# A change to a kernel

A Trainium2 kernel in raw Bass. Each change is traced through the code before it is run; then its result is given, and at the end why.

## The inputs

From the reference program:

~~~python
kernel_name = 'mk_decoder_postln_d1_seqx_r4_22a964'
~~~

The reference program's inputs, by name, type and shape:

~~~text
x: float32 [32, 256, 256]
ctx_1024: float32 [32, 120, 256]
L0_attn_latent_w: float32 [256, 72]
L0_attn_latent_b: float32 [72]
L0_attn_Wd_w: float32 [16, 256, 72]
L0_attn_Wd_b: float32 [16, 72]
L0_attn_out_w: float32 [1152, 256]
L0_attn_out_b: float32 [256]
L0_xattn_Wq: float32 [256, 16, 64]
L0_xattn_Wk: float32 [256, 16, 64]
L0_xattn_Wv: float32 [256, 16, 64]
L0_xattn_Wo: float32 [16, 64, 256]
L0_ffn_gate_w: float32 [16, 256]
L0_ffn_Wg: float32 [16, 512, 256]
L0_ffn_Wu: float32 [16, 512, 256]
L0_ffn_Wd: float32 [16, 256, 512]
L0_ffn_Ws_g: float32 [512, 256]
L0_ffn_Ws_u: float32 [512, 256]
L0_ffn_Ws_d: float32 [256, 512]
~~~

## The kernel

This version passes the check below. Parts that the changes do not touch are left out, as marked.

~~~python
from collections import namedtuple
from contextlib import ExitStack
import numpy as np
import concourse.bass as bass
from concourse import mybir
F32 = mybir.dt.float32
F32R = mybir.dt.float32r
U32 = mybir.dt.uint32
ALU = mybir.AluOpType
ACT = mybir.ActivationFunctionType
AXIS = mybir.AxisListType
P = 128
B, T, C = 32, 256, 256
H, L = 16, 72
S, DH = 120, 64
E, F = 16, 512
CAP = int(T * 2.0 / E)
KC = C // P
TT = T // P
# ... lines 20 to 24 left out
FT = F // P
GB = P // E
NG = B // GB
REST = 2 * L - P
# ... lines 29 to 32 left out
EPS = 1e-5
# ... lines 34 to 36 left out
Later = namedtuple("Later", "own base")
def need(eng, sem, count):
    if not isinstance(count, int) or count > 0:
        if isinstance(sem, Later):
            eng.wait_ge(sem.own, sem.base + count)
        else:
            eng.wait_ge(sem, count)
def need_alone(eng, sem, count, spare):
    need(eng, sem, count)
    if not isinstance(count, int) or count > 0:
        eng.sem_inc(spare, 1)
def upto(J, g, per=1, more=0):
    return J * (BODY * per) + (per * (g + 1) + more)
def upto_seq(J, b, per=1, more=0):
    return J * (SEQS * per) + (per * (b + 1) + more)
def upto_pair(J, pr, per=1, more=0):
    return J * (SEQS // 2 * per) + (per * (pr + 1) + more)
def upto_two(J, b, per=1, more=0):
    return J * (2 * per) + (per * (b + 1) + more)
# ... lines 56 to 61 left out
def two_exists(J, b):
    return not isinstance(J, int) or 0 <= 2 * J + b < B
def over_bodies(eng, body, first, end, after, begin=0):
    for J in range(begin, first):
# ... lines 66 to 69 left out
    for J in range(end, after):
        body(J)
def three(pe, out, stat_hi, stat_lo, mov_hi, mov_lo, start, stop):
    pe.matmul(out, stat_hi, mov_hi, start=start, stop=False, skip_group_check=True)
    pe.matmul(out, stat_hi, mov_lo, start=False, stop=False, skip_group_check=True)
    return pe.matmul(out, stat_lo, mov_hi, start=False, stop=stop, skip_group_check=True)
# ... lines 76 to 80 left out
class Alloc:
# ... lines 82 to 85 left out
    def sb(self, name, shape, dt=F32):
        return self.ctx.enter_context(self.nc.sbuf_tensor(f"{self.tag}_{name}", shape, dt))
# ... lines 88 to 95 left out
def f32(ap):
    return ap.bitcast(F32)
# ... lines 98 to 102 left out
SA_GROUPS = SA_BODY // (2 * NP)
GROUP = 2 * NP
GROUPS = B // 2
def upto_slot(J, g, per=1, more=0):
    return J * (SA_BODY * per) + (per * (g + 1) + more)
def upto_group(J, c, per=1, more=0):
    return J * (SA_GROUPS * per) + (per * (c + 1) + more)
def upto_row(J, c, i, per=1, more=0):
    return J * (2 * SA_GROUPS * per) + (per * (2 * c + i + 1) + more)
def upto_tile(J, t, per=1, more=0):
# ... lines 113 to 128 left out
TILE_MOVES = [sum(moves(piece) for piece in pieces(j)) for j in range(QT)]
def moved(J, t):
    later, t = divmod(t, SA_GROUPS * QT)
    own = [n for k, n in enumerate(TILE_MOVES * SA_GROUPS) if k % 2 == t % 2]
# ... lines 133 to 149 left out
        self.x_in, self.c_in = [al.sem(f"x_in{i}") for i in range(2)], al.sem("c_in")
        self.x1_out = [al.sem(f"x1_out{i}") for i in range(2)]
        self.o_mm, self.o_read = al.sem("sa_o_mm"), al.sem("sa_o_read")
    def flat(self, n):
        return [part[:].rearrange("p k n -> p (k n)") for part in self.w[CROSS[n]]]
def self_attention(nc, al, bank, ident, cross, d):
# ... lines 156 to 171 left out
    with ExitStack() as first:
        first.enter_context(nc.sbuf_tensor("sa_between", [P, (RING + 4) * 2 * 3 * P - 2 * KC * DIRECT * P], F32))
# ... lines 174 to 178 left out
        first.enter_context(nc.sbuf_tensor("sa_below", [P, 4 * RING * T + 2 * TT * C - used], F32))
# ... lines 180 to 183 left out
    x_res = al.sb("x_res", [P, 2, TT, C])
    res = al.sb("res", [P, 2, TT, C])
    x1 = al.sb("x1", [P, 2, TT, C])
    al.sb("behind", [P, 2 * H * C - 4 * RING * T - 3 * 2 * TT * C])
    obias, half = al.sb("obias", [P, C]), al.sb("half", [P, TT])
    stats, meanvar = al.sb("stats", [P, 2, TT, 6]), al.sb("meanvar", [P, 2, TT, 2])
    var_eps, rstd = al.sb("var_eps", [P, 2, TT]), al.sb("rstd", [P, 2, TT])
# ... lines 191 to 205 left out
    xT_in = al.sem("xT_in")
    res_in = [al.sem(f"res_in{i}") for i in range(2)]
    x1_out, o_mm, o_read = cross.x1_out, cross.o_mm, cross.o_read
# ... lines 209 to 220 left out
    st_done, mv_done, ve_done, rstd_done, x1_done = (
        al.sem("st_done"), al.sem("mv_done"), al.sem("ve_done"), al.sem("rstd_done"), al.sem("x1_done"))
    spare_dve, spare_pool, spare_sp = cross.spare["dve"], cross.spare["pool"], cross.spare["sp"]
# ... lines 224 to 238 left out
    READ, STATS, RSTD, X1 = (LAST + OL + 1, LAST + OL + 2), (GROUP + 14, 2 * GROUP + 2), (GROUP + 15, 2 * GROUP + 3), (2 * GROUP + 2, 2 * GROUP + 5)
# ... lines 240 to 258 left out
    def sync(sp):
# ... lines 260 to 272 left out
        for to, name in ((lbias, "lbias"), (hbias, "hbias"), (qbias, "qbias")):
# ... lines 274 to 314 left out
        def slot(J, m):
# ... lines 316 to 334 left out
            if t is not None and group_exists(J, c):
# ... lines 336 to 338 left out
                for h, lo, end, row in pieces(j):
# ... lines 340 to 348 left out
                    if lo < REST:
                        to = min(end, REST)
# ... lines 351 to 727 left out
    done = {"const": Later(const, 8), "xT_in": Later(xT_in, 32 * GROUPS), "res_in": [Later(res_in[i], 16 * GROUPS) for i in range(2)],
# ... lines 729 to 735 left out
def cross_attention(nc, al, bank, ident, weight_of, token_of, first, cross, d):
    al.sb("cross", [P, len(CROSS) * 2 * KC * H * DH])
# ... lines 738 to 753 left out
    half = al.sb("half", [P, TT])
# ... lines 755 to 763 left out
    x_res, res = al.sb("x_res", [P, TT, C]), al.sb("res", [P, TT, C])
    stats, meanvar = al.sb("stats", [P, TT, 6]), al.sb("meanvar", [P, TT, 2])
    var_eps, rstd = al.sb("var_eps", [P, TT]), al.sb("rstd", [P, TT])
# ... lines 767 to 778 left out
    x_in, c_in, res_in = cross.x_in, cross.c_in, al.sem("res_in")
    x2_out, x2T_out, o_mm, o_read, col_done = first.x2_out, first.x2T_out, first.o_mm, first.o_read, first.col_done
# ... lines 781 to 789 left out
    st_done, mv_done, ve_done, rstd_done, x2_done = (
        al.sem("st_done"), al.sem("mv_done"), al.sem("ve_done"), al.sem("rstd_done"), al.sem("x2_done"))
# ... lines 792 to 796 left out
    spare_dve, spare_pool, spare_act, spare_pe, spare_sp = (first.spare[n] for n in ("dve", "pool", "act", "pe", "sp"))
# ... lines 798 to 1038 left out
    def scalar(act):
        def slot(J, m):
# ... lines 1041 to 1051 left out
            if isinstance(J, int) and J == 0 and m == GATE_SPLIT:
                act.wait_ge(gate_in, 16)
                act.activation(gate[:, :, 0], gate_raw[:], ACT.Copy).then_inc(gatehi_done, 1)
            if m % NP in (1, 2) and seq_exists(J, m // NP):
                b, n = m // NP, m % NP - 1
                if isinstance(J, int) and J == 0 and m == 1:
                    act.wait_ge(cross.o_mm, B * NP)
# ... lines 1059 to 1066 left out
            if step_exists(J, g):
# ... lines 1068 to 1070 left out
                act.activation(q_hi[:, r], qk_bank(J, g)[:, 0:T], ACT.Copy).then_inc(qhi_done, 1)
# ... lines 1072 to 1080 left out
            if step_exists(J, g):
# ... lines 1082 to 1084 left out
                act.activation(c_hi[:, r], CX[:, 0:T], ACT.Copy).then_inc(cxhi_done, 1)
            g = m - TL
            if step_exists(J, g):
# ... lines 1088 to 1090 left out
                act.activation(pT_hi[:, r].rearrange("s h t -> s (h t)"), TR[0:S, :], ACT.Copy).then_inc(pThi_done, 1)
            if m % NP == X2T % NP and seq_exists(J, (m - X2T) // NP):
# ... lines 1093 to 1096 left out
                act.activation(x2T[:, 0].rearrange("p k t -> p (k t)"), XT[:], ACT.Copy).then_inc(x2Thi_done, 1)
            if m % NP == GATE % NP and seq_exists(J, (m - GATE) // NP):
# ... lines 1099 to 1101 left out
                act.activation(logits_T[:], GATE_T, ACT.Copy).then_inc(gT_done, 1)
# ... lines 1103 to 1116 left out
            if isinstance(J, int) and J == BODIES and m in W0_HI:
# ... lines 1118 to 1120 left out
                act.activation(first.hi[:, at], first.raw[:, at], ACT.Copy).then_inc(first.hi_done, 1)
            if isinstance(J, int) and J == BODIES and m in W1_HI:
# ... lines 1123 to 1126 left out
                act.activation(first.next_hi[:, at], first.next_raw[:, at], ACT.Copy).then_inc(first.hi_done, 1)
        return slot
    def vector(dve):
        def slot(J, m):
            if m % (2 * NP) == 0 and seq_exists(J, m // NP):
                need(dve, chi_done, upto_pair(J, m // (2 * NP)))
                dve.tensor_tensor(cT_lo[:], cT_raw[:], f32(cT_hi[:]), ALU.subtract).then_inc(clo_done, 1)
            if m % NP == 0 and seq_exists(J, m // NP):
                b = m // NP
                need(dve, xThi_done, upto_seq(J, b))
                dve.tensor_tensor(xT_lo[:, b % 2].rearrange("p k t -> p (k t)"), XT[:],
                                  f32(xT_hi[:, b % 2].rearrange("p k t -> p (k t)")), ALU.subtract).then_inc(xTlo_done, 1)
            if isinstance(J, int) and J == 0 and m == GATE_SPLIT:
                dve.wait_ge(gatehi_done, 1)
                dve.tensor_tensor(gate[:, :, 1], gate_raw[:], f32(gate[:, :, 0]), ALU.subtract).then_inc(gate_done, 1)
            if m % NP in (1, 2) and seq_exists(J, m // NP):
                b, n = m // NP, m % NP - 1
                if isinstance(J, int) and J == 0 and m == 1:
                    dve.wait_ge(cross.o_mm, B * NP)
# ... lines 1146 to 1151 left out
            if m % NP == NORM % NP and seq_exists(J, (m - NORM) // NP):
# ... lines 1153 to 1155 left out
                dve.tensor_tensor(res[:].rearrange("p t c -> p (t c)"), O[:, 0:TT * C],
                                  x_res[:].rearrange("p t c -> p (t c)"), ALU.add).then_inc(o_read, 1)
# ... lines 1158 to 1169 left out
            if step_exists(J, g):
# ... lines 1171 to 1174 left out
                dve.tensor_tensor(q_lo[:, r], qk_bank(J, g)[:, 0:T], f32(q_hi[:, r]), ALU.subtract).then_inc(qlo_done, 1)
# ... lines 1176 to 1182 left out
            if step_exists(J, g):
                r = g % RING
                need(dve, cxhi_done, upto(J, g))
                dve.tensor_tensor(c_lo[:, r], CX[:, 0:T], f32(c_hi[:, r]), ALU.subtract).then_inc(cxlo_done, 1)
            g = m - TL
            if step_exists(J, g):
                r = g % RING
                need(dve, pThi_done, upto(J, g))
                dve.tensor_tensor(pT_lo[:, r].rearrange("s h t -> s (h t)"), TR[0:S, :],
                                  f32(pT_hi[:, r].rearrange("s h t -> s (h t)")), ALU.subtract).then_inc(pTlo_done, 1)
# ... lines 1193 to 1200 left out
            if m % NP == NORM % NP and seq_exists(J, (m - NORM) // NP):
                b = (m - NORM) // NP
                need(dve, o_read, upto_seq(J, b))
                for t in range(TT):
                    dve.bn_stats(stats[:, t], res[:, t]).then_inc(st_done, 1)
                need_alone(dve, st_done, upto_seq(J, b, TT), spare_dve)
                for t in range(TT):
                    dve.bn_aggr(meanvar[:, t], stats[:, t]).then_inc(mv_done, 1)
                need(dve, mv_done, upto_seq(J, b, TT))
                dve.tensor_scalar(var_eps[:], meanvar[:, :, 1], EPS, None, ALU.add).then_inc(ve_done, 1)
            if m % NP == X2T % NP and seq_exists(J, (m - X2T) // NP):
                b = (m - X2T) // NP
                need(dve, x2Thi_done, upto_seq(J, b))
                dve.tensor_tensor(x2T[:, 1].rearrange("p k t -> p (k t)"), XT[:],
                                  f32(x2T[:, 0].rearrange("p k t -> p (k t)")), ALU.subtract).then_inc(x2Tlo_done, 1)
            if m % NP == (GATE + 1) % NP and seq_exists(J, (m - GATE - 1) // NP):
# ... lines 1217 to 1220 left out
                dve.tensor_reduce(logits[:, b % SEQS], LOGITS.rearrange("p (t h e) -> p t e h", h=2, e=E), AXIS.X,
                                  ALU.add).then_inc(g_done, 1)
            u = group_at(J, m, SOFT)
            if u is not None:
# ... lines 1225 to 1228 left out
                dve.tensor_tensor(ex[:], rows_of, bc(best[:]), ALU.subtract).then_inc(soft, 1)
            u = group_at(J, m, SOFT + 1)
            if u is not None:
                need(dve, soft_exp, J + (u + 1))
                dve.tensor_reduce(rows_total[:], ex[:], AXIS.X, ALU.add).then_inc(soft, 1)
# ... lines 1234 to 1273 left out
            if isinstance(J, int) and J == BODIES and m in W0_HI:
# ... lines 1275 to 1277 left out
                dve.tensor_tensor(first.lo[:, at], first.raw[:, at], f32(first.hi[:, at]), ALU.subtract).then_inc(first.lo_done, 1)
            if isinstance(J, int) and J == BODIES and m == W1_DOWN:
                dve.wait_ge(first.hi_done, 6)
                dve.tensor_tensor(first.next_lo[:, WD], first.next_raw[:, WD], f32(first.next_hi[:, WD]),
                                  ALU.subtract).then_inc(first.lo_done, 1)
        return slot
    return Engines(sync, gpsimd, tensor, scalar, vector)
CHUNK = 512
CHUNKS = B * CAP // CHUNK
XBODY = 2 * CHUNKS
# ... lines 1288 to 1327 left out
class FirstExpert:
    def __init__(self, al):
        with ExitStack() as lent:
# ... lines 1331 to 1334 left out
            lent.enter_context(al.nc.sbuf_tensor("first_between", [P, 2 * N_W], F32))
            self.next_hi, self.next_lo = (lent.enter_context(al.nc.sbuf_tensor(f"next_w_{n}", [P, N_W], F32R)) for n in ("hi", "lo"))
        self.x_in = [al.sem(f"first_x_in{i}") for i in range(2)]
# ... lines 1338 to 1341 left out
        self.o_mm, self.o_read, self.col_done = al.sem("ca_o_mm"), al.sem("ca_o_read"), al.sem("col_done")
class ExpertWeights:
    def __init__(self, al, first):
# ... lines 1345 to 1348 left out
        shared = [(n, [P, k, KC * F // k]) for n, k in (("sg", KC), ("su", KC), ("sd", FT))]
# ... lines 1350 to 1353 left out
        self.shared = list(zip(raw, hi, lo))
# ... lines 1355 to 1359 left out
def experts(al, bank, ident, weight_of, token_of, ahead, first, done, d):
# ... lines 1361 to 1365 left out
    act_g = al.sb("act_g", [P, 2, CHUNK])
    hid = al.sb("hid", [P, 2, CHUNK])
    h_hi, h_lo = al.split("h", [P, 2, FT, CHUNK])
    out = al.sb("out", [P, 2, CHUNK // P, C])
    x_in = first.x_in
    added = [al.sem(f"added{i}") for i in range(2)]
    xhi_done, xlo_done = done["qhi_done"], done["ylo_done"]
    tokens_done, to_tokens_done, x_tr = done["x1_done"], done["xres_done"], done["s_mm"]
    spare_pool, spare_act, spare_dve = (first.spare[n] for n in ("pool", "act", "dve"))
    g_mm, u_mm, gelu_done, hid_done = done["pv_mm"], al.sem("u_mm"), done["yhi_done"], al.sem("hid_done")
    hhi_done, hlo_done = al.sem("hhi_done"), al.sem("hlo_done")
    d_mm, act_out, dve_out = done["p_tr"], al.sem("act_out"), al.sem("dve_out")
    DB, GB, UB = bank[2:4], bank[4:6], bank[6:8]
    def xt_bank(J, n):
        return DB if isinstance(J, int) and J == 0 and n < 2 else bank[0:2]
# ... lines 1381 to 1387 stand in the diff
    y = al.sb("y", [P, 2, TT, C])
# ... lines 1389 to 1395 stand in the diff
    SGL, SDL, SNL = 0, 1, 2
    FP = FT // 2
# ... lines 1398 to 1403 stand in the diff
        return not isinstance(J, int) or 0 <= XBODY * J + n < E * CHUNKS
    def added_by(J, n):
        return J * (8 * XBODY * TILES) + 16 * TILES * (n // 2 + 1)
    def of_chunk(J, n):
        if isinstance(J, int) and 0 <= XBODY * J + n < XBODY:
            return (XBODY * J + n) % 2, (XBODY * J + n) // 2
        return n // CHUNKS % 2, n % CHUNKS
    def expert_at(J, n):
        if isinstance(J, int) and 0 <= XBODY * J + n < XBODY:
            return (XBODY * J + n) % 2
# ... lines 1414 to 1418 left out
    GL, DL = 1, 2
# ... lines 1420 to 1430 left out
    def sync(sp):
        def part(J, n, f):
            if f == 0:
                e = n // CHUNKS
                if exists(J, n) and n % CHUNKS == 0 and not (isinstance(J, int) and J == 0):
# ... lines 1436 to 1440 left out
                    if isinstance(J, int) and J == 1:
                        for k, (at, name, inner) in enumerate(((WG, "eg", F), (WU, "eu", F), (WD, "ed", C))):
                            sp.wait_ge(hid_done, FT * e + k + 1)
# ... lines 1444 to 1447 left out
                if isinstance(J, int) and J == 1 and n == 2:
                    sp.wait_ge(first.o_mm, B * NP)
                    for k, ((raw, _, _), name) in enumerate(zip(ahead.shared, ("sg", "su", "sd"))):
                        sp.wait_ge(hid_done, 2 * FT + k + 1)
                        sp.dma_start(raw[:], d[name].rearrange("(k p) n -> p k n", p=P)).then_inc(ahead.shared_in, 16)
        def shared_body(J):
            for i in range(2):
                if two_exists(J, i):
                    need(sp, su_mm, upto_two(J, i - 2, FP))
                    sp.dma_start(f32(sx[:, i].rearrange("p h k t -> p (h k t)")), d["x2T"][J * 2 + i]).then_inc(sx_in[i].own, 16)
                if two_exists(J, i - 2):
# ... lines 1459 to 1477 stand in the diff
            if f != ROWS:
                return
            i, (e, c), new = n % 2, of_chunk(J, n), n % CHUNKS == 0 and not (isinstance(J, int) and J == 0)
            if exists(J, n):
                if new:
                    need_alone(pool, x_tr, n_of(J, (e - 1) * CHUNKS - 1), spare_pool)
                    pool.tensor_copy(tokens[:, e], token_of[:, J * 2 + e]).then_inc(tokens_done.own, 1)
                    need_alone(pool, tokens_done, J * 2 + (e - 1), spare_pool)
                if not (isinstance(J, int) and J == 0 and n < 2):
# ... lines 1487 to 1492 left out
                    for t in range(TILES):
                        j = c * TILES + t
                        pool.indirect_dma_start(x_raw[:, i, t], None, d["x2"].rearrange("b t c -> (b t) c"),
                                                bass.IndirectOffsetOnAxis(ap=of[:, j:j + 1], axis=0)).then_inc(x_in[i], 16)
            m = n - XBODY
            if exists(J, m):
                e, c = of_chunk(J, m)
                new = n % CHUNKS == 0 and not (isinstance(J, int) and J == 1)
                if new:
                    for k in range(2):
                        need_alone(pool, added[k], added_by(J, m - 2 + k), spare_pool)
                    pool.tensor_copy(to_tokens[:, e], token_of[:, J * 2 + (e - 2)]).then_inc(to_tokens_done.own, 1)
                    need_alone(pool, to_tokens_done, J * 2 + (e - 3), spare_pool)
# ... lines 1506 to 1508 left out
                need_alone(pool, added[1 - i], added_by(J, m - 1), spare_pool)
                need_alone(pool, act_out, n_of(J, m), spare_pool)
                need_alone(pool, dve_out, n_of(J, m), spare_pool)
                of = token_of[:, e] if isinstance(J, int) and J == 1 else to_tokens[:, e]
                for t in range(TILES):
                    j = c * TILES + t
                    pool.indirect_dma_start(d["acc"].rearrange("b t c -> (b t) c"),
                                            bass.IndirectOffsetOnAxis(ap=of[:, j:j + 1], axis=0), out[:, i, t], None,
# ... lines 1517 to 1523 stand in the diff
            pool.memset(half[:], -0.5).then_inc(const.own, 1)
            need(pool, const, 1)
            over_bodies(pool, shared_body, 2, B // 2, B // 2 + 2)
        return part, shared
    def tensor(pe):
        def split_done(J, n, part):
            e, _ = of_chunk(J, n)
            if isinstance(J, int) and J * XBODY + n < XBODY:
# ... lines 1532 to 1537 left out
        def part(J, m, f):
            n = m - GL
            if exists(J, n) and f < FT:
# ... lines 1541 to 1544 left out
                if isinstance(J, int) and J == 0 and n == 0 and f == 1:
                    pe.wait_ge(first.o_read, B)
                wg, wu = [(weights(w_hi, e, part, F), weights(w_lo, e, part, F)) for part in (WG, WU)]
                fs = slice(f * P, f * P + P)
                need(pe, gelu_done, n_of(J, n, FT, f - FT - 1))
                for k in range(KC):
                    mm = three(pe, GB[f % 2][:], wg[0][:, k, fs], wg[1][:, k, fs], x_hi[:, i, k], x_lo[:, i, k],
                               k == 0, k == KC - 1)
                mm.then_inc(g_mm.own, 1)
                need(pe, hid_done, n_of(J, n, FT, f - FT - 1))
                for k in range(KC):
                    mm = three(pe, UB[f % 2][:], wu[0][:, k, fs], wu[1][:, k, fs], x_hi[:, i, k], x_lo[:, i, k],
                               k == 0, k == KC - 1)
                mm.then_inc(u_mm, 1)
            if f == ROWS:
                rows(J, m)
# ... lines 1561 to 1566 stand in the diff
                i = n % 2
                if isinstance(J, int) and J == 0 and n == 2:
                    pe.wait_ge(first.col_done, BODIES)
                need(pe, x_in[i], J * (8 * XBODY * TILES) + 16 * TILES * (n // 2 + 1))
                need(pe, xlo_done, n_of(J, n - 1))
                for k in range(KC):
                    for t in range(TILES):
                        mm = pe.transpose(xt_bank(J, n)[k][:, t * P:t * P + P], x_raw[:, i, t, k * P:k * P + P], ident[:])
                mm.then_inc(x_tr.own, 1)
        def down_half(n, second):
            if exists(0, n):
# ... lines 1578 to 1585 left out
                for f in range(FT // 2, FT) if second else range(FT // 2):
                    need(pe, hlo_done, n_of(0, n, FT, f - FT + 1))
                    for t in range(CHUNK // P):
                        ts = slice(t * P, t * P + P)
                        to = DB[t // 2][:, (t % 2) * C:(t % 2) * C + C]
                        mm = three(pe, to, h_hi[:, i, f, ts], h_lo[:, i, f, ts], wd[0][:, f], wd[1][:, f],
                                   f == 0 and t % 2 == 0, f == FT - 1)
                        if f == FT - 1 and t % 2:
                            mm.then_inc(d_mm.own, 1)
        def down(J, n):
            if exists(J, n):
                i, (e, _) = n % 2, of_chunk(J, n)
                split_done(J, n, 1)
                need(pe, hlo_done, n_of(J, n, FT))
                need(pe, act_out, n_of(J, n - 1))
                need(pe, dve_out, n_of(J, n - 1))
                wd = weights(w_hi, e, WD, C), weights(w_lo, e, WD, C)
                for t in range(CHUNK // P):
                    ts = slice(t * P, t * P + P)
                    to = DB[t // 2][:, (t % 2) * C:(t % 2) * C + C]
                    for f in range(FT):
# ... lines 1607 to 1631 stand in the diff
                    if starts(J, b):
                        pe.wait_ge(act_out, ALL)
                    if starts(J, b, 1):
                        pe.wait_ge(dve_out, ALL)
                    need(pe, shlo_done, upto_two(J, b, FP))
                    need(pe, o_read, upto_two(J, b - 2))
                    for t in range(TT):
                        ts = slice(t * P, t * P + P)
# ... lines 1640 to 1646 stand in the diff
    def scalar(act):
        def split(J, e, part):
            at = PARTS[part]
            if part == 0:
                need(act, w_in[e], J * 48 + 48)
                need(act, u_mm, n_of(J, last_use(J, e), FT))
            need(act, d_mm, n_of(J, last_use(J, e) if part else last_use(J, e) - 1, 2))
            act.activation(w_hi[e][:, at], w_raw[e][:, at], ACT.Copy).then_inc(whi_done, 1)
        def part(J, m, f):
# ... lines 1656 to 1660 left out
            if exists(J, n):
                i = n % 2
                if f == 0:
                    need(act, d_mm, n_of(J, n - 2, 2))
                if f < FT:
                    need(act, g_mm, n_of(J, n, FT, f - FT + 1))
                    need(act, hid_done, n_of(J, n, FT, f - FT - 1))
                    act.activation(act_g[:, f % 2], GB[f % 2][:], ACT.Gelu).then_inc(gelu_done.own, 1)
                if 0 < f <= FT:
                    need(act, hid_done, n_of(J, n, FT, f - FT))
                    act.activation(h_hi[:, i, f - 1], hid[:, (f - 1) % 2], ACT.Copy).then_inc(hhi_done, 1)
            if f == ROWS:
                if isinstance(J, int) and J == 1 and m == 3:
                    act.wait_ge(ahead.shared_in, 48)
                    for raw, hi, _ in ahead.shared:
# ... lines 1676 to 1681 stand in the diff
        def rows(J, n):
            if exists(J, n):
                i = n % 2
                need(act, x_tr, n_of(J, n))
                need(act, u_mm, n_of(J, n - 2, FT))
                for k in range(KC):
                    ins = act.activation(x_hi[:, i, k], xt_bank(J, n)[k][:], ACT.Copy)
                ins.then_inc(xhi_done.own, 1)
        def evict(J, n):
            if exists(J, n):
                i, (_, c) = n % 2, of_chunk(J, n)
                if isinstance(J, int) and J == 0 and n == 0:
                    act.wait_ge(first.col_done, BODIES)
                need(act, added[i], added_by(J, n - 2))
                need_alone(act, d_mm, n_of(J, n, 2, -1), spare_act)
                for t in range(2):
                    j = c * TILES + t
# ... lines 1699 to 1724 stand in the diff
    def vector(dve):
        def split(J, e, part):
            at = PARTS[part]
            need(dve, whi_done, split_by(J, e, part))
            dve.tensor_tensor(w_lo[e][:, at], w_raw[e][:, at], f32(w_hi[e][:, at]), ALU.subtract).then_inc(wlo_done, 1)
        def part(J, m, f):
            if f == 0 and splits(J, m):
# ... lines 1732 to 1735 left out
            if exists(J, n):
                i = n % 2
                if f < FT:
                    need(dve, u_mm, n_of(J, n, FT, f - FT + 1))
                    need(dve, gelu_done, n_of(J, n, FT, f - FT + 1))
                    need(dve, hhi_done, n_of(J, n, FT, f - FT - 1))
                    need(dve, hlo_done, n_of(J, n, FT, f - FT - 1))
                    dve.tensor_tensor(hid[:, f % 2], act_g[:, f % 2], UB[f % 2][:], ALU.mult).then_inc(hid_done, 1)
                if 0 < f <= FT:
                    need(dve, hhi_done, n_of(J, n, FT, f - FT))
                    dve.tensor_tensor(h_lo[:, i, f - 1], hid[:, (f - 1) % 2], f32(h_hi[:, i, f - 1]),
                                      ALU.subtract).then_inc(hlo_done, 1)
            if f == ROWS:
                if isinstance(J, int) and J == 1 and m == 3:
                    for k, (raw, hi, lo) in enumerate(ahead.shared):
                        dve.wait_ge(ahead.shared_hi, k + 1)
# ... lines 1752 to 1757 stand in the diff
        def rows(J, n):
            if exists(J, n):
                i = n % 2
                need(dve, xhi_done, n_of(J, n))
                for k in range(KC):
                    ins = dve.tensor_tensor(x_lo[:, i, k], xt_bank(J, n)[k][:], f32(x_hi[:, i, k]), ALU.subtract)
                ins.then_inc(xlo_done.own, 1)
        def evict(J, n):
            if exists(J, n):
                i, (_, c) = n % 2, of_chunk(J, n)
                if isinstance(J, int) and J == 0 and n == 0:
                    dve.wait_ge(first.col_done, BODIES)
                need(dve, added[i], added_by(J, n - 2))
                need_alone(dve, d_mm, n_of(J, n, 2), spare_dve)
                for t in range(2, TILES):
                    j = c * TILES + t
# ... lines 1774 to 1788 stand in the diff
                    need_alone(dve, st_done, upto_two(J, b, TT), spare_dve)
                    for t in range(TT):
                        dve.bn_aggr(meanvar[:, t], stats[:, t]).then_inc(mv_done.own, 1)
# ... lines 1792 to 1815 stand in the diff
                        ins = dve.tensor_scalar(y[:, b % 2, t], res[:, t], meanvar[:, t, 0:1], rstd[:, t:t + 1],
                                                ALU.subtract, ALU.mult)
                    ins.then_inc(y_done.own, 1)
        def shared():
            over_bodies(dve, shared_body, 3, B // 2, B // 2 + 2)
        return part, shared
    return Engines(sync, gpsimd, tensor, scalar, vector)
def program(nc, d):
    with ExitStack() as ctx:
        al = Alloc(nc, ctx, "all")
        bank = [ctx.enter_context(nc.psum_tensor(f"bank{i}", [P, 512], F32)) for i in range(8)]
# ... lines 1827 to 1836 left out
                                   pattern=[[-1, P]], channel_multiplier=1).then_inc(made, 1)
                pool.wait_ge(made, 2)
        whole_program = Alloc(nc, ctx, "whole")
        first = FirstExpert(whole_program)
        with ExitStack() as lent:
            cross = CrossAhead(Alloc(nc, lent, "early", whole_program), first)
# ... lines 1843 to 1848 stand in the diff
            @block.sync
            def _(sp):
                chunk_part, shared = ex.sync(sp)
                whole(sp, sa.sync(sp), ca.sync(sp), chunk_part, SA_BODIES, SA_BODIES, BODIES, BODIES + 1, 2, XBODIES)
                shared()
            @block.gpsimd
            def _(pool):
                chunk_part, shared = ex.gpsimd(pool)
                whole(pool, sa.gpsimd(pool), ca.gpsimd(pool), chunk_part, SA_BODIES, SA_BODIES, BODIES, BODIES + 1, 2, XBODIES + 1)
                shared()
            @block.tensor
            def _(pe):
                chunk_part, shared = ex.tensor(pe)
# ... lines 1862 to 1864 left out
            def _(act):
                chunk_part, shared = ex.scalar(act)
# ... lines 1867 to 1869 left out
            def _(dve):
                chunk_part, shared = ex.vector(dve)
# ... lines 1872 to 1911 left out
~~~

## The check

Each version is built for the chip and then run in the instruction-level simulator with its race detector on. The run must end, and the outputs must be finite and agree with the reference within bounds. A version can fail by a data race, a semaphore race, a deadlock, NaN or inf, wrong values, a read of memory that it has not written, or a refusal by the build. The simulator fills memory that was never written with NaN and refuses most reads of bytes that still belong to an earlier tile.

## Change 1, to the kernel above

~~~diff
--- before.py
+++ after.py
@@ -1381,7 +1381,7 @@
     sg, su, sd = ((hi, lo) for _, hi, lo in ahead.shared)
     half = al.sb("half", [P, TT])
     sx = al.sb("sx", [P, 2, 2, KC, T], F32R)
-    x_res = al.sb("x_res", [P, TT, C])
+    x_res = al.sb("x_res", [P, 2, TT, C])
     res = al.sb("res", [P, TT, C])
     stats, meanvar = al.sb("stats", [P, TT, 6]), al.sb("meanvar", [P, TT, 2])
     var_eps, rstd = al.sb("var_eps", [P, TT]), al.sb("rstd", [P, TT])
@@ -1389,7 +1389,7 @@
     const, shared_lo = done["const"], al.sem("shared_lo")
     sx_in = done["res_in"]
     y_out = [al.sem(f"y_out{i}") for i in range(2)]
-    res_in = done["xT_in"]
+    res_in = done["ca_x_in"]
     sg_mm, su_mm, sgelu_done, shid_done = done["kvT_mm"], done["kv_tr"], done["xhi_done"], done["kvTa_done"]
     shhi_done, shlo_done, sd_mm, o_read = done["kvhi_done"], done["kv_done"], done["q_mm"], done["qlo_done"]
     st_done, mv_done, ve_done, rstd_done, y_done = (done[n] for n in ("st_done", "mv_done", "ve_done", "rstd_done", "inv_done"))
@@ -1398,6 +1398,10 @@
     ALL = E * CHUNKS
     def starts(J, b, n=0):
         return isinstance(J, int) and 2 * J + b == n
+    def before_last(J, m):
+        return isinstance(J, int) and XBODY * J + m - DL == ALL - 1
+    def last_row(J, b):
+        return starts(J, b, B - 1)
     def n_of(J, n, per=1, more=0):
         return J * (XBODY * per) + (per * (n + 1) + more)
     def exists(J, n):
@@ -1459,19 +1463,24 @@
                     if starts(J, i - 2):
                         for k in range(2):
                             sp.wait_ge(added[k], 16 * TILES * ALL // 2)
-                    need(sp, o_read, upto_two(J, i - 3))
-                    sp.dma_start(x_res[:], d["acc"][J * 2 + (i - 2)].rearrange("(t p) c -> p t c", p=P)).then_inc(res_in.own, 16)
+                    need(sp, o_read, upto_two(J, i - 4))
+                    sp.dma_start(x_res[:, i % 2], d["acc"][J * 2 + (i - 2)].rearrange("(t p) c -> p t c", p=P)).then_inc(res_in[i % 2].own, 16)
                 if two_exists(J, i - 4):
                     k = i % 2
-                    need(sp, y_done, upto_two(J, i - 4))
-                    sp.dma_start(d["out"][J * 2 + (i - 4)].rearrange("(t p) c -> p t c", p=P), y[:, k]).then_inc(y_out[k], 16)
+                    if last_row(J, i - 4):
+                        for t in range(TT):
+                            need(sp, y_done, upto_two(J, i - 4, 1, t))
+                            sp.dma_start(d["out"][J * 2 + (i - 4)][t * P:(t + 1) * P], y[:, k, t]).then_inc(y_out[k], 16)
+                    else:
+                        need(sp, y_done, upto_two(J, i - 4))
+                        sp.dma_start(d["out"][J * 2 + (i - 4)].rearrange("(t p) c -> p t c", p=P), y[:, k]).then_inc(y_out[k], 16)
         def shared():
             for i in range(2):
                 sp.wait_ge(first.x2_out[i], 32 * (B // 2))
             sp.wait_ge(first.x2T_out, 16 * B)
             over_bodies(sp, shared_body, 2, B // 2, B // 2 + 2)
             for i in range(2):
-                sp.wait_ge(y_out[i], 16 * (B // 2))
+                sp.wait_ge(y_out[i], 16 * (B // 2 + (i == (B - 1) % 2)))
         return part, shared
     def gpsimd(pool):
         def part(J, n, f):
@@ -1517,7 +1526,11 @@
                                             compute_op=ALU.add).then_inc(added[i], 16)
         def shared_body(J):
             for m in range(2):
-                if two_exists(J, m - SNL):
+                if last_row(J, m - SNL):
+                    for t in range(TT):
+                        need(pool, ve_done, upto_two(J, m - SNL, 1, t))
+                        pool.tensor_tensor(rstd[:, t:t + 1], var_eps[:, t:t + 1], half[:, t:t + 1], ALU.pow).then_inc(rstd_done.own, 1)
+                elif two_exists(J, m - SNL):
                     need(pool, ve_done, upto_two(J, m - SNL))
                     pool.tensor_tensor(rstd[:], var_eps[:], half[:], ALU.pow).then_inc(rstd_done.own, 1)
         def shared():
@@ -1561,6 +1574,8 @@
             if f in (DOWN, DOWN_END) and isinstance(J, int) and J == 0:
                 down_half(downs(J, m), f == DOWN_END)
             elif f == DOWN:
+                if before_last(J, m):
+                    shared_up(0, 0)
                 down(J, downs(J, m))
         def rows(J, n):
             if exists(J, n):
@@ -1607,25 +1622,27 @@
                         mm = three(pe, to, h_hi[:, i, f, ts], h_lo[:, i, f, ts], wd[0][:, f], wd[1][:, f], f == 0, f == FT - 1)
                     if t % 2:
                         mm.then_inc(d_mm.own, 1)
+        def shared_up(J, b):
+            i = b % 2
+            if starts(J, b):
+                pe.wait_ge(shared_lo, len(ahead.shared))
+                need(pe, gelu_done, ALL * FT)
+                pe.wait_ge(hid_done, ALL * FT)
+            need(pe, sx_in[i], J * 16 + 16 * (b // 2 + 1))
+            for fp in range(FP):
+                for to, w, read, mmd in ((GB[fp], sg, sgelu_done, sg_mm), (UB[fp], su, shid_done, su_mm)):
+                    need(pe, read, upto_two(J, b - 1, FP, fp - FP + 1))
+                    for f in range(2):
+                        fs = slice((2 * fp + f) * P, (2 * fp + f + 1) * P)
+                        for k in range(KC):
+                            mm = three(pe, to[:, f * T:f * T + T], w[0][:, k, fs], w[1][:, k, fs], sx[:, i, 0, k], sx[:, i, 1, k],
+                                       k == 0, k == KC - 1)
+                    mm.then_inc(mmd.own, 1)
         def shared_body(J):
             for m in range(2):
                 b = m - SGL
-                if two_exists(J, b):
-                    i = b % 2
-                    if starts(J, b):
-                        pe.wait_ge(shared_lo, len(ahead.shared))
-                        need(pe, gelu_done, ALL * FT)
-                        pe.wait_ge(hid_done, ALL * FT)
-                    need(pe, sx_in[i], J * 16 + 16 * (b // 2 + 1))
-                    for fp in range(FP):
-                        for to, w, read, mmd in ((GB[fp], sg, sgelu_done, sg_mm), (UB[fp], su, shid_done, su_mm)):
-                            need(pe, read, upto_two(J, b - 1, FP, fp - FP + 1))
-                            for f in range(2):
-                                fs = slice((2 * fp + f) * P, (2 * fp + f + 1) * P)
-                                for k in range(KC):
-                                    mm = three(pe, to[:, f * T:f * T + T], w[0][:, k, fs], w[1][:, k, fs], sx[:, i, 0, k], sx[:, i, 1, k],
-                                               k == 0, k == KC - 1)
-                            mm.then_inc(mmd.own, 1)
+                if two_exists(J, b) and not starts(J, b):
+                    shared_up(J, b)
                 b = m - SDL
                 if two_exists(J, b):
                     i = b % 2
@@ -1640,7 +1657,8 @@
                         to = DB[i][:, t * C:t * C + C]
                         for f in range(FT):
                             mm = three(pe, to, h_hi[:, i, f, ts], h_lo[:, i, f, ts], sd[0][:, f], sd[1][:, f], f == 0, f == FT - 1)
-                    mm.then_inc(sd_mm.own, 1)
+                        if t == TT - 1 or last_row(J, b):
+                            mm.then_inc(sd_mm.own, 1)
         def shared():
             over_bodies(pe, shared_body, 2, B // 2, B // 2 + 2)
         return part, shared
@@ -1676,6 +1694,8 @@
                         act.activation(hi[:], raw[:], ACT.Copy).then_inc(ahead.shared_hi, 1)
                 rows(J, m)
             if f == EVICT:
+                if before_last(J, m):
+                    shared_up(0, 0)
                 evict(J, downs(J, m))
                 if splits(J, m) and down_late(J, m):
                     split(J, m // CHUNKS, 1)
@@ -1699,26 +1719,28 @@
                     ins = act.activation(out[:, i, t], DB[0][:, t * C:t * C + C], ACT.Copy,
                                          scale=weight_of[:, expert_at(J, n), j:j + 1])
                 ins.then_inc(act_out, 1)
+        def shared_up(J, b):
+            i = b % 2
+            if starts(J, b):
+                act.wait_ge(hid_done, ALL * FT)
+            for fp in range(FP):
+                need(act, sg_mm, upto_two(J, b, FP, fp - FP + 1))
+                need(act, shid_done, upto_two(J, b - 1, FP, fp - FP + 1))
+                act.activation(act_g[:, fp], GB[fp][:], ACT.Gelu).then_inc(sgelu_done.own, 1)
+            if starts(J, b):
+                need(act, d_mm, 2 * (ALL - 1))
+            if starts(J, b, 1):
+                need(act, d_mm, 2 * ALL)
+            need(act, sd_mm, upto_two(J, b - 2))
+            for fp in range(FP):
+                need(act, shid_done, upto_two(J, b, FP, fp - FP + 1))
+                act.activation(h_hi[:, i, 2 * fp:2 * fp + 2, 0:T], hid[:, fp].rearrange("p (f t) -> p f t", t=T),
+                               ACT.Copy).then_inc(shhi_done.own, 1)
         def shared_body(J):
             for m in range(2):
                 b = m - SGL
-                if two_exists(J, b):
-                    i = b % 2
-                    if starts(J, b):
-                        act.wait_ge(hid_done, ALL * FT)
-                    for fp in range(FP):
-                        need(act, sg_mm, upto_two(J, b, FP, fp - FP + 1))
-                        need(act, shid_done, upto_two(J, b - 1, FP, fp - FP + 1))
-                        act.activation(act_g[:, fp], GB[fp][:], ACT.Gelu).then_inc(sgelu_done.own, 1)
-                    if starts(J, b):
-                        need(act, d_mm, 2 * (ALL - 1))
-                    if starts(J, b, 1):
-                        need(act, d_mm, 2 * ALL)
-                    need(act, sd_mm, upto_two(J, b - 2))
-                    for fp in range(FP):
-                        need(act, shid_done, upto_two(J, b, FP, fp - FP + 1))
-                        act.activation(h_hi[:, i, 2 * fp:2 * fp + 2, 0:T], hid[:, fp].rearrange("p (f t) -> p f t", t=T),
-                                       ACT.Copy).then_inc(shhi_done.own, 1)
+                if two_exists(J, b) and not starts(J, b):
+                    shared_up(J, b)
         def shared():
             over_bodies(act, shared_body, 2, B // 2, B // 2 + 2)
         return part, shared
@@ -1752,6 +1774,8 @@
                         dve.tensor_tensor(lo[:], raw[:], f32(hi[:]), ALU.subtract).then_inc(shared_lo, 1)
                 rows(J, m)
             if f == EVICT:
+                if before_last(J, m):
+                    shared_up(0, 0)
                 evict(J, downs(J, m))
                 if splits(J, m) and down_late(J, m):
                     split(J, m // CHUNKS, 1)
@@ -1774,15 +1798,45 @@
                     ins = dve.tensor_scalar(out[:, i, t], DB[1][:, (t - 2) * C:(t - 1) * C], weight_of[:, expert_at(J, n), j:j + 1],
                                             None, ALU.mult)
                 ins.then_inc(dve_out, 1)
+        def shared_up(J, b):
+            i = b % 2
+            if starts(J, b):
+                dve.wait_ge(hhi_done, ALL * FT)
+                dve.wait_ge(hlo_done, ALL * FT)
+            need(dve, sd_mm, upto_two(J, b - 2))
+            for fp in range(FP):
+                need(dve, su_mm, upto_two(J, b, FP, fp - FP + 1))
+                need(dve, sgelu_done, upto_two(J, b, FP, fp - FP + 1))
+                need(dve, shhi_done, upto_two(J, b - 1, FP, fp - FP + 1))
+                need(dve, shlo_done, upto_two(J, b - 1, FP, fp - FP + 1))
+                dve.tensor_tensor(hid[:, fp], act_g[:, fp], UB[fp][:], ALU.mult).then_inc(shid_done.own, 1)
+            for fp in range(FP):
+                need(dve, shhi_done, upto_two(J, b, FP, fp - FP + 1))
+                dve.tensor_tensor(h_lo[:, i, 2 * fp:2 * fp + 2, 0:T], hid[:, fp].rearrange("p (f t) -> p f t", t=T),
+                                  f32(h_hi[:, i, 2 * fp:2 * fp + 2, 0:T]), ALU.subtract).then_inc(shlo_done.own, 1)
+        def last_stats(J, b):
+            need(dve, res_in[b % 2], J * 16 + 16 * (b // 2 + 1))
+            need(dve, y_done, upto_two(J, b - 1))
+            for t in range(TT):
+                need(dve, sd_mm, upto_two(J, b, 1, t))
+                dve.tensor_tensor(res[:, t], DB[b % 2][:, t * C:t * C + C], x_res[:, b % 2, t], ALU.add).then_inc(o_read.own, 1)
+                need(dve, o_read, upto_two(J, b, 1, t))
+                dve.bn_stats(stats[:, t], res[:, t]).then_inc(st_done.own, 1)
+                need_alone(dve, st_done, upto_two(J, b - 1, TT, t + 1), spare_dve)
+                dve.bn_aggr(meanvar[:, t], stats[:, t]).then_inc(mv_done.own, 1)
+                need(dve, mv_done, upto_two(J, b - 1, TT, t + 1))
+                dve.tensor_scalar(var_eps[:, t:t + 1], meanvar[:, t, 1:2], EPS, None, ALU.add).then_inc(ve_done.own, 1)
         def shared_body(J):
             for m in range(2):
                 b = m - SNL
-                if two_exists(J, b):
+                if last_row(J, b):
+                    last_stats(J, b)
+                elif two_exists(J, b):
                     need(dve, sd_mm, upto_two(J, b))
-                    need(dve, res_in, J * 32 + 16 * (b + 1))
+                    need(dve, res_in[b % 2], J * 16 + 16 * (b // 2 + 1))
                     need(dve, y_done, upto_two(J, b - 1))
                     dve.tensor_tensor(res[:].rearrange("p t c -> p (t c)"), DB[b % 2][:],
-                                      x_res[:].rearrange("p t c -> p (t c)"), ALU.add).then_inc(o_read.own, 1)
+                                      x_res[:, b % 2].rearrange("p t c -> p (t c)"), ALU.add).then_inc(o_read.own, 1)
                     need(dve, o_read, upto_two(J, b))
                     for t in range(TT):
                         dve.bn_stats(stats[:, t], res[:, t]).then_inc(st_done.own, 1)
@@ -1792,24 +1846,16 @@
                     need(dve, mv_done, upto_two(J, b, TT))
                     dve.tensor_scalar(var_eps[:], meanvar[:, :, 1], EPS, None, ALU.add).then_inc(ve_done.own, 1)
                 b = m - SGL
-                if two_exists(J, b):
-                    i = b % 2
-                    if starts(J, b):
-                        dve.wait_ge(hhi_done, ALL * FT)
-                        dve.wait_ge(hlo_done, ALL * FT)
-                    need(dve, sd_mm, upto_two(J, b - 2))
-                    for fp in range(FP):
-                        need(dve, su_mm, upto_two(J, b, FP, fp - FP + 1))
-                        need(dve, sgelu_done, upto_two(J, b, FP, fp - FP + 1))
-                        need(dve, shhi_done, upto_two(J, b - 1, FP, fp - FP + 1))
-                        need(dve, shlo_done, upto_two(J, b - 1, FP, fp - FP + 1))
-                        dve.tensor_tensor(hid[:, fp], act_g[:, fp], UB[fp][:], ALU.mult).then_inc(shid_done.own, 1)
-                    for fp in range(FP):
-                        need(dve, shhi_done, upto_two(J, b, FP, fp - FP + 1))
-                        dve.tensor_tensor(h_lo[:, i, 2 * fp:2 * fp + 2, 0:T], hid[:, fp].rearrange("p (f t) -> p f t", t=T),
-                                          f32(h_hi[:, i, 2 * fp:2 * fp + 2, 0:T]), ALU.subtract).then_inc(shlo_done.own, 1)
+                if two_exists(J, b) and not starts(J, b):
+                    shared_up(J, b)
                 b = m - SNL
-                if two_exists(J, b):
+                if last_row(J, b):
+                    need(dve, y_out[b % 2], J * 16 + 16 * (b // 2))
+                    for t in range(TT):
+                        need(dve, rstd_done, upto_two(J, b, 1, t))
+                        dve.tensor_scalar(y[:, b % 2, t], res[:, t], meanvar[:, t, 0:1], rstd[:, t:t + 1],
+                                          ALU.subtract, ALU.mult).then_inc(y_done.own, 1)
+                elif two_exists(J, b):
                     need(dve, rstd_done, upto_two(J, b))
                     need(dve, y_out[b % 2], J * 16 + 16 * (b // 2))
                     for t in range(TT):
@@ -1843,6 +1889,7 @@
             with ExitStack() as sa_lent:
                 sa, done = self_attention(nc, Alloc(nc, sa_lent, "sa", whole_program), bank, ident, cross, d)
             ca = cross_attention(nc, Alloc(nc, lent, "ca", whole_program), bank, ident, weight_of, token_of, first, cross, d)
+        done["ca_x_in"] = [Later(x_in, 16 * (B // 2)) for x_in in cross.x_in]
         ahead = ExpertWeights(Alloc(nc, ctx, "ahead", whole_program), first)
         ex = experts(Alloc(nc, ctx, "ex", whole_program), bank, ident, weight_of, token_of, ahead, first, done, d)
         with nc.Block() as block:
~~~

### Trace

1. The hunks in order, with B=32, TT=2, FT=4, FP=2, CAP=32, CHUNKS=2, XBODY=4, ALL=32, SGL=0, SDL=1, SNL=2.
- `x_res` gains a two-slot axis (2 KiB per partition more).
- `res_in` becomes a pair, `done["ca_x_in"]`, in place of `done["xT_in"]`.
- `before_last` and `last_row` are new.
- sync: slot-wise `x_res` loads, an `o_read` wait one row looser, the last output stored in two DMAs, the final `y_out` wait raised for one parity.
- gpsimd: the last row's `rstd` is made per column.
- tensor, scalar, vector: `shared_up` is factored out, and row 0's call moves into `part`, ahead of the last chunk's `down` or `evict`. It touches GB, UB, `sx`, `act_g`, `hid`, `h_hi`, `h_lo`.
- tensor: the last row increments `sd_mm` once per t, in bank `DB[1]`.
- vector: `last_stats` and a per-t `y` for the last row.
- program: `done["ca_x_in"]` is built with base 16*(B//2).

2. `x_res` grows by 2*256*4 = 2048 bytes per partition. No total can be formed from the printed lines. The tensors after it (`res`, `stats`, `y`) move up, but are written only in the shared phase, after the expert work that feeds it.

3. Does the new `res_in` count agree? Row r = 2J+i-2 is loaded with `.then_inc(res_in[i % 2].own, 16)`. The vector engine waits `J * 16 + 16 * (b // 2 + 1)` with b=-2 or -1, which is 16J. Row 0 at J=1 needs 16; row 15 at J=8, b=-1 needs 128, and it is the eighth odd row; row 31 at J=16 needs 256, the sixteenth. The base of 256 assumes 16 per sequence on each `cross.x_in`. The increments of `cross.x_in` are left out, so the base cannot be confirmed; nothing printed contradicts it. The name is set before `experts(...)` is called.

4. Is a slot of `x_res` overwritten early? The load of row 2J+i-2 waits `upto_two(J, i - 4)` = 2J+i-3 reads, so rows through 2J+i-4 are read. That last row is the previous tenant of the same slot. The slot is free.

5. When does `before_last` hold? 4J+m-2 = 31 gives J=8, m=1. Chunk 31 then goes down, in a partial body that has to be static. PE's up part has n=m-1, and 32 does not exist there, so chunk 31's up work ran at m=0. The call happens once, and `not starts(J, b)` removes the original one.

6. Can the moved call deadlock? PE waits `shared_lo` 3, `gelu_done` 128, `hid_done` 128 and `sx_in[0]` 16. Chunk 31's gelu and hid are upstream of its down. The sync engine's `shared_body(0)` computes an `su_mm` wait of -2, so none, and loads `sx` without needing the new call. For row 0 PE's `sgelu_done` and `shid_done` counts are fp-1, at most 0, so PE reaches `down(31)` alone. ScalarE waits `d_mm` 62, which is chunk 30, already issued. Then both evictions wait for chunk 31. No cycle shows.

7. Does row 0 disturb chunk 31's `h`? Row 0 uses `h_hi[:, 0]` and `h_lo[:, 0]`; chunk 31 is in slot 1. Slot 0 belonged to chunk 30, whose reads end at `d_mm` 62. ScalarE waits for that itself, and the vector engine's `h_lo` write follows through `shhi_done`. GB and UB are free by `gelu_done` and `hid_done` 128. `act_g` and `hid` are covered by `hid_done`, `hhi_done` and `hlo_done` 128. Row 1's slot is guarded by `starts(J, b, 1)` with `d_mm` 64.

8. The last row's counts. `last_row` holds at J=16, b=-1 on PE (m=0), the vector engine and gpsimd (m=1), and at J=17, b=-3 on sync. All these bodies are in the static range 16..17.
- `sd_mm`: 31 after row 30, then 32 and 33. The waits are `upto_two(16, -1, 1, t)` = 32+t.
- `o_read`, `ve_done`, `rstd_done`: the same 32 and 33.
- `st_done` and `mv_done`: `upto_two(16, -2, 2, t + 1)` = 62+t+1, that is 63 and 64.
- `y_done` on sync: `upto_two(17, -3, 1, t)` = 34-2+t = 32+t.
- `y_out[1]`: 240 before the last write, 15 rows; final 256+16 = 272, and the wait is 16*17 = 272.
All agree.

9. Same-engine hazards in `last_stats`: the add is followed by an `o_read` wait, `bn_stats` by `st_done`, `bn_aggr` by `mv_done`. `y_done` 31 protects `res`, `meanvar` and `rstd` of row 30. gpsimd's `rstd[:, t:t + 1]` operands are [P,1] fp32 in SBUF, and it touches no PSUM. The output slice `d["out"][31][t * P:(t + 1) * P]` matches `y[:, 1, t]`, [128, 256].

10. The PSUM side of row 31. PE writes `to = DB[i][:, t * C:t * C + C]` with i = -1 % 2 = 1: t=0 fills columns 0..255 of bank 3, t=1 columns 256..511 of the same bank. After t=0 comes `mm.then_inc(sd_mm.own, 1)`, value 32, and PE goes straight on with FT*3 = 12 matmuls for t=1. No wait stands between, only the earlier `need` lines before the t loop.
The vector engine waits `upto_two(J, b, 1, t)` = 32 and runs `dve.tensor_tensor(res[:, t], DB[b % 2][:, t * C:t * C + C], ...)`, reading columns 0..255 of bank 3. Is anything ordering that read against PE's t=1 writes? The read needs only 32; PE's t=1 waits for nothing from the vector engine after t=0. Nothing does.

11. Do disjoint columns save it? The Trainium skill's PSUM page says a TensorE write and a VectorE read on one bank and quadrant collide even at disjoint columns, raise `PSUM_COLLISION` and give readers wrong data; its rule is to guard by bank, not address. The earlier code incremented `sd_mm` once, after t=1, so the whole bank was finished before the read. The printed chunk path keeps this too: `d_mm` is raised on odd t, once per bank, and `sg_mm` after both halves of a bank.

12. Could timing hide it? Before row 31 the vector engine finishes row 29's `y`, then handles row 30: add, statistics, a wait for gpsimd's `pow`, two `y` operations. PE starts row 31's down once `shlo_done` for row 31 arrives, from the vector engine's J=15, m=1. PE may finish t=1 before the read is reached. The overlap is therefore schedule-dependent, but no semaphore excludes it, so a check by order meets an unordered pair in one bank.

13. The value of t=0 is not harmed by t=1's start flag: by the same page `first_mm` clears bits, not data. Wrong sums from accumulation are not expected.

14. Weighing: counts, slots, hazards and the moved row 0 close. Two things stay open, the unseen base of `ca_x_in` and step 10. Step 10 is the concrete fault: bank 3 is read by the vector engine after `sd_mm` 32 while PE's second half of the same bank is unordered with it. The forecast is a race on that PSUM bank; a pass remains possible if the detector compares only bytes or if only actual overlap in time counts.

Verdict before the run: it fails with a data race (chance of passing: 36 in 100).

### Result

The version failed with a data race.

~~~text
PsumBankConflict: PSUM bank conflict (core 0): DVE READ(bank3) and the earlier PE WRITE(bank3) both use PSUM bank 3, partitions 0-31, and nothing orders them: the earlier instruction is PE instruction #22642 and engine DVE is only synchronized with PE instructions through #22630.
Prior Instruction I-33150 :  PE Matmult out=[dt.float32@bank3_set+256:[[512, 128], [1, 256]]] in=[dt.float32r@ahead_sd_hi_set+768:[[1024, 128], [1, 256]], dt.float32r@ex_h_lo_set+3712:[[4096, 128], [1, 128]]] start_tensor_calc=False stop_tensor_calc=True tile_size=(128, 128) tile_position=(0, 0)  update:S[sa_q_mm]++1
Current Instruction I-54055 : DVE TensorTensor wait:S[sa_q_mm]>=176 out=[dt.float32@ex_res_set:[[512, 128], [1, 256]]] in=[dt.float32@bank3_set:[[512, 128], [1, 256]], dt.float32@ex_x_res_set+512:[[1024, 128], [1, 256]]] op=AluOpType.add  update:S[sa_qlo_done]++1
~~~

## Trying a fix

Step 10 found this: DVE's wait `sa_q_mm`>=176 covers PE #22630; #22642, twelve matmuls later, ends t=1 in bank 3. A repair must supply separate banks per half. `UB[0]` serves: its last reader, row 31's `hid`, precedes `shlo_done` 64, which PE awaits.

~~~diff
--- before.py
+++ after.py
@@ -1655,5 +1655,5 @@
                     for t in range(TT):
                         ts = slice(t * P, t * P + P)
-                        to = DB[i][:, t * C:t * C + C]
+                        to = (UB[0] if t and last_row(J, b) else DB[i])[:, t * C:t * C + C]
                         for f in range(FT):
                             mm = three(pe, to, h_hi[:, i, f, ts], h_lo[:, i, f, ts], sd[0][:, f], sd[1][:, f], f == 0, f == FT - 1)
@@ -1820,5 +1820,5 @@
             for t in range(TT):
                 need(dve, sd_mm, upto_two(J, b, 1, t))
-                dve.tensor_tensor(res[:, t], DB[b % 2][:, t * C:t * C + C], x_res[:, b % 2, t], ALU.add).then_inc(o_read.own, 1)
+                dve.tensor_tensor(res[:, t], (UB[0] if t else DB[b % 2])[:, t * C:t * C + C], x_res[:, b % 2, t], ALU.add).then_inc(o_read.own, 1)
                 need(dve, o_read, upto_two(J, b, 1, t))
                 dve.bn_stats(stats[:, t], res[:, t]).then_inc(st_done.own, 1)
~~~

The t=0 read stays in bank 3, which PE no longer writes after count 32; t=1 goes to `UB[0]`, bank 6, and is read after count 33. Row 32 does not exist, so nothing refills bank 6. Counts and space are unchanged. The remaining risk is a second fault in the per-column normalisation or the two output stores, which the stopped run may not have reached; their printed counts agree, so a pass is likely. Chance of passing: 88 in 100.

The patched version passed the check.

The pass confirms that bank 3 receives no unordered matmul once count 32 releases its reader, and that the per-column steps and both output stores hold in the simulator; the patched version was not run on a chip. It cures the fault, adds no wait and gives up no overlap. "A repair must supply separate banks per half" is too strict: a PE wait for `o_read` 32 before t=1 would also order the pair.

## Why change 1 failed

The deciding rule comes from the Trainium skill's PSUM page: TensorE and VectorE have to be kept apart per bank and quadrant, even at disjoint columns. Before the change, `sd_mm` rose once, after both halves, which protected the read. A chip would be harmed whenever the two overlap: the page reports `PSUM_COLLISION` and wrong data for the reader. Whether they overlap in time was not run.

The trace in hindsight. Step 10 decided it, and step 11 gave the rule; both hold.

The result settles step 12's doubt and the hedge in step 14: the check goes by order and by bank, not by bytes or actual overlap. The base of `ca_x_in` in step 3 rested on left-out increments; the patched version keeps it and passes, so the simulator accepts it. Step 5 took the static body and the value of `downs` from left-out lines, and step 2 could form no space total; the patched version builds with the larger `x_res`.

To carry over. When a change signals a PSUM bank's result in halves so that a reader can start earlier, check that the producer's remaining matmuls go to another bank, go to quadrants that the reader does not touch, or wait for that read; disjoint columns of one bank are not enough.
